# A change to a kernel

A Trainium2 kernel in Tile for eight cores. Each change is traced through the code before it is run; then its result is given, and at the end why.

## The reference

~~~python
import numpy as np
import jax
import jax.numpy as jnp
def _softmax(x, axis=-1):
    return jax.nn.softmax(x, axis=axis)
def _gelu(x):
    return jax.nn.gelu(x, approximate=True)
def _silu(x):
    return jax.nn.silu(x)
def _sigmoid(x):
    return jax.nn.sigmoid(x)
def _layernorm(x, axis=-1, eps=1e-05):
    m = jnp.mean(x, axis=axis, keepdims=True)
    v = jnp.var(x, axis=axis, keepdims=True)
    return (x - m) / jnp.sqrt(v + eps)
def _scatter_add(tgt, idx, src, axis=0):
    return tgt.at[idx].add(src)
def _segment_sum(src, seg, n):
    return jax.ops.segment_sum(src, seg, n)
kernel_name = 'mk_prb_d1_jaxref_r8_b42707'
def setup_float32(seed: int=0):
    np.random.seed(seed)
    _w = jnp.asarray
    def _L0_attn_setup():
        import jax, jax.numpy as jnp
        import numpy as np
        B, T, D, R = (4, 256, 128, 32)
        key = jax.random.key(0)
        kx, ku = jax.random.split(key)
        x = jax.random.normal(kx, (B, T, D), dtype=jnp.float32)
        U = jax.random.normal(ku, (D, R), dtype=jnp.float32) * 0.05
        return {'x': x, 'U': U}
    _L0_attn_in = _L0_attn_setup()
    def _L0_ffn_setup():
        import jax, jax.numpy as jnp
        import numpy as np
        B, S, H = (4, 256, 128)
        E, K = (8, 2)
        I_R, I_S = (4 * H, 8 * H)
        CAP_FACTOR = 1.25
        SCALE = 1.0
        key = jax.random.key(0)
        ks = jax.random.split(key, 9)
        std = 0.02
        return {'x': jax.random.normal(ks[0], (B, S, H), jnp.float32), 'router_w': std * jax.random.normal(ks[1], (E, H), jnp.float32), 'rg': std * jax.random.normal(ks[2], (E, H, I_R), jnp.float32), 'ru': std * jax.random.normal(ks[3], (E, H, I_R), jnp.float32), 'rd': std * jax.random.normal(ks[4], (E, I_R, H), jnp.float32), 'sg': std * jax.random.normal(ks[5], (H, I_S), jnp.float32), 'su': std * jax.random.normal(ks[6], (H, I_S), jnp.float32), 'sd': std * jax.random.normal(ks[7], (I_S, H), jnp.float32)}
    _L0_ffn_in = _L0_ffn_setup()
    _d = {'L0_attn_x': _L0_attn_in['x'], 'L0_attn_U': _L0_attn_in['U'], 'L0_ffn_router_w': _L0_ffn_in['router_w'], 'L0_ffn_rg': _L0_ffn_in['rg'], 'L0_ffn_ru': _L0_ffn_in['ru'], 'L0_ffn_rd': _L0_ffn_in['rd'], 'L0_ffn_sg': _L0_ffn_in['sg'], 'L0_ffn_su': _L0_ffn_in['su'], 'L0_ffn_sd': _L0_ffn_in['sd']}
    _x0 = _d['L0_attn_x']
    _d['L0_attn_x'] = jax.random.normal(jax.random.fold_in(jax.random.key(0), 1), (4, 512, 128), dtype=_x0.dtype)
    del _x0
    return _d
def reference_float32(L0_attn_x, L0_attn_U, L0_ffn_router_w, L0_ffn_rg, L0_ffn_ru, L0_ffn_rd, L0_ffn_sg, L0_ffn_su, L0_ffn_sd):
    def _L0_attn_ref(x, U):
        import jax, jax.numpy as jnp
        import numpy as np
        B, T, D, R = (4, 256, 128, 32)
        y = jnp.einsum('btd,dr->btr', x, U)
        n = jnp.sum(y * y, axis=-1)
        cross = jnp.einsum('btr,bjr->btj', y, y)
        dist_sq = n[:, :, None] + n[:, None, :] - 2.0 * cross
        attn = jax.nn.softmax(-dist_sq, axis=-1)
        return jnp.einsum('btj,bjd->btd', attn, x)
    def _L0_ffn_ref(x, router_w, rg, ru, rd, sg, su, sd):
        import jax, jax.numpy as jnp
        import numpy as np
        B, S, H = (4, 256, 128)
        E, K = (8, 2)
        I_R, I_S = (4 * H, 8 * H)
        CAP_FACTOR = 1.25
        SCALE = 1.0
        b, s, h = x.shape
        T = b * s
        capacity = max(int(CAP_FACTOR * T / E), 1)
        xf = x.reshape(T, h)
        eps = jnp.finfo(x.dtype).eps
        xn = xf * jax.lax.rsqrt(jnp.mean(xf * xf, axis=-1, keepdims=True) + eps)
        logits = xn @ router_w.T
        probs = jax.nn.softmax(logits, axis=-1)
        topk_p, topk_i = jax.lax.top_k(probs, K)
        rw = topk_p / jnp.sum(topk_p, axis=-1, keepdims=True)
        one_hot = jax.nn.one_hot(topk_i, E, dtype=x.dtype)
        mask = one_hot.sum(1)
        wdense = (one_hot * rw[..., None]).sum(1)
        sel = mask.T.astype(bool)
        order = jnp.argsort(~sel, axis=1, stable=True)
        dispatch = order[:, :capacity]
        count = sel.sum(axis=1)
        valid = (jnp.arange(capacity)[None, :] < count[:, None]).astype(x.dtype)
        xg = xf[dispatch]
        gate = jax.nn.silu(jnp.einsum('ech,ehi->eci', xg, rg))
        up = jnp.einsum('ech,ehi->eci', xg, ru)
        eout = jnp.einsum('eci,eih->ech', gate * up, rd)
        w = jnp.take_along_axis(wdense.T, dispatch, axis=1)
        contrib = eout * (w * valid)[..., None]
        routed = jnp.zeros_like(xf).at[dispatch.reshape(-1)].add(contrib.reshape(-1, h))
        shared = jax.nn.silu(x @ sg) * (x @ su) @ sd
        return shared + SCALE * routed.reshape(b, s, h)
    x = L0_attn_x
    xn = _layernorm(x, axis=-1)
    x = x + _L0_attn_ref(xn, L0_attn_U) + _L0_ffn_ref(xn, L0_ffn_router_w, L0_ffn_rg, L0_ffn_ru, L0_ffn_rd, L0_ffn_sg, L0_ffn_su, L0_ffn_sd)
    return x
_drawn_inputs = setup_float32
def setup_float32(seed=0):
    import zlib
    import numpy as np
    out = dict(_drawn_inputs(seed))
    spreads = {}
    factors = {'L0_attn_U': 8.0,
     'L0_ffn_router_w': 8.0,
     'L0_ffn_rg': 8.0,
     'L0_ffn_ru': 8.0,
     'L0_ffn_rd': 8.0,
     'L0_ffn_sg': 6.802,
     'L0_ffn_su': 6.762,
     'L0_ffn_sd': 6.765}
    for name, (base, spread) in spreads.items():
        noise = np.random.default_rng([zlib.crc32(name.encode()), seed]).standard_normal(out[name].shape)
        drawn = base * np.exp(spread * noise) if base else spread * noise
        out[name] = jnp.asarray(drawn.astype(out[name].dtype))
    for name, factor in factors.items():
        out[name] = (out[name] * factor).astype(out[name].dtype)
    return out
def setup_inputs():
    return {k: jnp.asarray(v).astype(jnp.bfloat16) for k, v in setup_float32(0).items()}
def reference(**inputs):
    out = reference_float32(**{k: v.astype(jnp.float32) for k, v in inputs.items()})
    return jax.tree.map(lambda v: v.astype(jnp.bfloat16), out)
~~~

## The kernel

This version passes the check below.

~~~python
import concourse.bass as bass
from concourse import mybir
A = mybir.AluOpType
F = mybir.ActivationFunctionType
AX = mybir.AxisListType
BF = mybir.dt.bfloat16
FH = mybir.dt.float16
FP = mybir.dt.float32
ENG = mybir.EngineType
CAP = 320
CHUNKS = [(0, 128), (128, 128), (256, 64)]
BIG = 1024.0
OFFMAX = 400.0
LN_EPS = 1e-5
RMS_EPS = 1.1920928955078125e-07
NR = 132
def input_shard_spec():
    return {
        "L0_attn_x": (("core_a", "core_b"), "hbm", None),
        "L0_ffn_rg": (("core_a", "core_b", "hbm"), None, None),
        "L0_ffn_ru": (("core_a", "core_b", "hbm"), None, None),
        "L0_ffn_rd": (("core_a", "core_b", "hbm"), None, None),
    }
def kernel(tc, ins, outs):
    nc = tc.nc
    with (
        tc.sbuf_pool(name="sb", bufs=1) as sb,
        tc.psum_pool(name="ps", bufs=1) as ps,
        tc.manual_schedule(engines={ENG.PE, ENG.Activation, ENG.DVE, ENG.Pool, ENG.SP}),
    ):
        body(tc, nc, sb, ps, ins, outs)
def body(tc, nc, sb, ps, ins, outs):
    V, G, T, SC = nc.vector, nc.gpsimd, nc.tensor, nc.scalar
    x_d = ins["L0_attn_x"][:, :, :].rearrange("a t h -> (a t) h")
    out_d = outs[0][:, :, :].flatten_outer_dims().rearrange("(r i q j) h -> i q r (j h)", r=8, i=2, j=2)
    def S(shape, dtype, name):
        return sb.tile(shape, dtype, name=name)
    def P(shape, dtype, name, bank):
        return ps.tile(shape, dtype, name=name, tag=bank, bufs=1)
    x = S([128, 2, 128], BF, "x")
    nc.sync.dma_start(out=x[:], in_=x_d.rearrange("(i p) h -> p i h", i=2))
    SC.preload_act_table(F.Sqrt)
    rwt = S([128, 8], BF, "rwt")
    with nc.allow_non_contiguous_dma("2 KB"):
        SC.dma_start(out=rwt[:], in_=ins["L0_ffn_router_w"][:, :].rearrange("e h -> h e"))
    rg = S([128, 512], BF, "rg")
    nc.sync.dma_start(out=rg[:], in_=ins["L0_ffn_rg"][:, :, :].rearrange("e h i -> h (e i)"))
    ru = S([128, 512], BF, "ru")
    nc.sync.dma_start(out=ru[:], in_=ins["L0_ffn_ru"][:, :, :].rearrange("e h i -> h (e i)"))
    sg = S([128, 1024], BF, "sg")
    nc.sync.dma_start(out=sg[:], in_=ins["L0_ffn_sg"][:, :])
    su = S([128, 1024], BF, "su")
    nc.sync.dma_start(out=su[:], in_=ins["L0_ffn_su"][:, :])
    u = S([128, 32], BF, "u")
    nc.sync.dma_start(out=u[:], in_=ins["L0_attn_U"][:, :])
    rd = S([128, 4, 128], BF, "rd")
    sd = S([128, 8, 128], BF, "sd")
    ones_b = S([128, 128], BF, "ones_b")
    V.memset(ones_b[:], 1.0)
    wz = S([128, 512], BF, "wz")
    V.memset(wz[:], 0.0)
    xw_all = S([128, 8, 2 * NR], BF, "xw_all")
    V.memset(xw_all[:].rearrange("p r (i f) -> p r i f", i=2)[:, :, :, 1:2], 1.0)
    kq_all = S([128, 8, 256], BF, "kq_all")
    kq_all = S([32, 8, 256], BF, "kq_all")
    pid_v = V.partition_id()
    ident = S([128, 128], BF, "ident")
    G.affine_select(out=ident[:], in_=ones_b[:], pattern=[[-1, 128]], compare_op=A.is_equal,
                    fill=0.0, base=0, channel_multiplier=1)
    tri_i = S([128, 128], BF, "tri_i")
    G.affine_select(out=tri_i[:], in_=ones_b[:], pattern=[[1, 128]], compare_op=A.is_ge,
                    fill=0.0, base=0, channel_multiplier=-1)
    rot = S([128, 128], BF, "rot")
    G.affine_select(out=rot[:], in_=ones_b[:], pattern=[[-1, 128]], compare_op=A.is_equal,
                    fill=0.0, base=-1, channel_multiplier=1)
    G.affine_select(out=rot[:, 0:127], in_=rot[:, 0:127], pattern=[[0, 127]], compare_op=A.is_ge,
                    fill=-1.0, base=-1, channel_multiplier=1)
    pint = S([128, 1], mybir.dt.int32, "pint")
    G.iota(pint[:], [[0, 1]], base=0, channel_multiplier=1)
    tri_b = S([128, 128], BF, "tri_b")
    V.scalar_tensor_tensor(tri_b[:], ident[:], BIG - 1.0, tri_i[:], A.mult, A.add)
    V.tensor_scalar(pint[:], pint[:], 15, None, A.bitwise_and)
    eps2 = S([128, 2], FP, "eps2")
    V.memset(eps2[:, 0:1], LN_EPS)
    V.memset(eps2[:, 1:2], RMS_EPS * LN_EPS)
    before = S([128, 16, 16], BF, "before")
    V.memset(before[:, 8:16], 0.0)
    cap16 = S([128, 16], FP, "cap16")
    V.memset(cap16[:], float(CAP))
    offi = S([128, 17], mybir.dt.int32, "offi")
    V.memset(offi[:, 0:1], 0)
    ks = S([128, 512], BF, "ks")
    qt = S([128, 256], BF, "qt")
    SC.copy(qt[:], wz[:, 0:256])
    SC.copy(ks[:], wz[:])
    SC.activation(ks[32:64], wz[32:64], F.Copy, bias=-1.0)
    xgb = S([128, 256], BF, "xgb")
    V.memset(xgb[:, 192:256], 0.0)
    eh = [S([128, 4, 128], BF, f"eh{k}") for k in range(3)]
    V.memset(eh[2][:, :, 64:128], 0.0)
    pwarm = P([128, 512], FP, "pwarm", "b")
    def warm(n, cols=128):
        for _ in range(n):
            T.matmul(pwarm[:, 0:cols], lhsT=ones_b[:], rhs=wz[:, 0:cols], start=True, stop=True)
    msg = S([128, 32], BF, "msg")
    msg_all = S([128, 8, 32], BF, "msg_all")
    xw = S([128, 2 * NR], BF, "xw")
    xn = xw[:].rearrange("p (i f) -> p i f", i=2)
    xn_all = xw_all[:].rearrange("p r (i f) -> p r i f", i=2)
    cw = S([128, 16], BF, "cw")
    cw_all = S([128, 8, 16], BF, "cw_all")
    nk = S([128, 2], FP, "nk")
    nk_all = S([128, 8, 2], FP, "nk_all")
    eo = [S([n, 128], BF, f"eo{k}") for k, (_, n) in enumerate(CHUNKS)]
    eo_all = [S([128, n // 16, 128], BF, f"eo_all{k}") for k, (_, n) in enumerate(CHUNKS)]
    fin = S([128, 2, 128], BF, "fin")
    fin_d = S([128, 8, 2, 128], BF, "fin_d")
    pf = S([128, 1], FP, "pf")
    V.tensor_copy(pf[:], pint[:])
    pid_t = T.partition_id()
    warm(2, 384)
    warm(1, 256)
    shared = [msg_all[:], xw_all[:], cw_all[:], kq_all[:], nk_all[:]] + [t[:] for t in eo_all] + [fin_d[0:64], fin_d[64:128]]
    with tc.collective(replica_groups=[list(range(8))], shared_outs=shared, sems=11) as cc:
        s_msg, s_xa, s_xb, s_xc, s_kq, s_nk, s_e0, s_e1, s_e2, s_f0, s_f1 = cc.sems
        s_e = [s_e0, s_e1, s_e2]
        iota_c = S([128, 128, 4], BF, "iota_c")
        G.iota(iota_c[:], [[1, 128], [0, 4]], base=1, channel_multiplier=0,
               allow_small_or_imprecise_dtypes=True)
        cidx = S([128, 20], FP, "cidx")
        G.iota(cidx[:], [[16, 20]], base=int(BIG), channel_multiplier=0, allow_small_or_imprecise_dtypes=True)
        em = S([128, 2, 8], BF, "em")
        G.affine_select(out=em[:], in_=ones_b[:, 0:16].rearrange("p (i e) -> p i e", i=2), pattern=[[0, 2], [-16, 8]],
                        compare_op=A.is_ge, fill=0.0, base=0, channel_multiplier=1)
        G.affine_select(out=em[:], in_=em[:], pattern=[[0, 2], [16, 8]],
                        compare_op=A.is_ge, fill=0.0, base=15, channel_multiplier=-1)
        def bcast(dst, src, sem):
            n = cc.remote_dma_broadcast_einops(dst, src, remote_sem=sem, repeat="R p f -> S p R f")
            cc.wait_inc(sem, n, acquire=[dst])
        pxt = P([128, 2, 128], BF, "pxt", "g0")
        for i in range(2):
            T.transpose(pxt[:, i], x[:, i], ident[:])
        warm(2)
        pws = P([128, 8], FP, "pws", "g2")
        T.matmul(pws[:], lhsT=ones_b[:], rhs=rwt[:], start=True, stop=True)
        xt = S([128, 2, 128], BF, "xt")
        SC.copy(xt[:], pxt[:])
        warm(2)
        st = S([128, 2, 6], FP, "st")
        mv = S([128, 2, 2], FP, "mv")
        for i in range(2):
            V.bn_stats(st[:, i], x[:, i])
        for i in range(2):
            V.bn_aggr(mv[:, i], st[:, i])
        sq = S([128, 4], FP, "sq")
        SC.activation(sq[:, 0:2], mv[:, :, 1], F.Sqrt, bias=eps2[:, 0:1])
        SC.activation(sq[:, 2:4], mv[:, :, 1], F.Sqrt, scale=1.0 + RMS_EPS, bias=eps2[:, 1:2])
        SC.preload_act_table(F.Silu)
        rs = S([128, 4], FP, "rs")
        pl = P([128, 2, 8], FP, "pl", "a")
        for i in range(2):
            T.matmul(pl[:, i], lhsT=xt[:, i], rhs=rwt[:], start=True, stop=True)
        warm(1)
        prg = P([128, 512], FP, "prg", "s0")
        T.matmul(prg[:], lhsT=rot[:], rhs=rg[:], start=True, stop=True)
        pru = P([128, 512], FP, "pru", "s1")
        T.matmul(pru[:], lhsT=rot[:], rhs=ru[:], start=True, stop=True)
        corr = S([128, 2, 8], FP, "corr")
        V.tensor_tensor(corr[:], pws[:].unsqueeze(1).to_broadcast([128, 2, 8]),
                        mv[:, :, 0:1].to_broadcast([128, 2, 8]), A.mult)
        lg = S([128, 2, 8], FP, "lg")
        m8 = S([128, 2, 8], FP, "m8")
        def layernorm(i):
            V.tensor_scalar(xn[:, i, 2:130], x[:, i], mv[:, i, 0:1], rs[:, i:i + 1], A.subtract, A.mult)
        V.reciprocal(rs[:, 0:2], sq[:, 0:2])
        V.tensor_tensor(lg[:], pl[:], corr[:], A.subtract)
        layernorm(0)
        bcast(xw_all[:, :, 2:130], xw[:, 2:130], s_xa)
        for i in range(2):
            V.max(m8[:, i], lg[:, i])
        V.reciprocal(rs[:, 2:4], sq[:, 2:4])
        sel = S([128, 2, 8], BF, "sel")
        V.tensor_tensor(sel[:], lg[:], m8[:, :, 1:2].to_broadcast([128, 2, 8]), A.is_ge)
        pp = P([128, 2, 8], FP, "pp", "g3")
        T.matmul(pp[:], lhsT=tri_i[:], rhs=sel[:], start=True, stop=True)
        pc = P([128, 16], FP, "pc", "g2")
        T.matmul(pc[:], lhsT=ones_b[:], rhs=sel[:].rearrange("p i e -> p (i e)"), start=True, stop=True)
        sm = S([128, 2], FP, "sm")
        zb = S([128, 2], FP, "zb")
        V.tensor_tensor(sm[:], m8[:, :, 0], m8[:, :, 1], A.add)
        layernorm(1)
        V.scalar_tensor_tensor(zb[:], sm[:], -0.5, rs[:, 2:4], A.mult, A.mult)
        V.tensor_tensor(msg[:, 0:16].rearrange("p (i e) -> p i e", i=2), pp[:], sel[:], A.mult)
        V.tensor_copy(msg[:, 16:32], pc[:])
        bcast(msg_all[:], msg[:], s_msg)
        bcast(xw_all[:, :, NR + 2:NR + 130], xw[:, NR + 2:NR + 130], s_xb)
        pxn = P([128, 2, 128], BF, "pxn", "g1")
        for i in range(2):
            T.transpose(pxn[:, i], xn[:, i, 2:130], ident[:])
        xnt = S([128, 256], BF, "xnt")
        V.tensor_copy(xnt[:], pxn[:].rearrange("p i t -> p (i t)"))
        pk = P([128, 256], FP, "pk", "a")
        rep = S([128, 2, 8, 16], BF, "rep")
        V.tensor_copy(rep[:], sel[:].unsqueeze(3).to_broadcast([128, 2, 8, 16]))
        reps = [rep[:, i].rearrange("p e b -> p (e b)") for i in range(2)]
        th = S([128, 2, 8], FP, "th")
        for i in range(2):
            SC.activation(th[:, i], lg[:, i], F.Tanh, scale=rs[:, 2 + i:3 + i], bias=zb[:, i:i + 1])
        V.tensor_scalar(cw[:], th[:].rearrange("p i e -> p (i e)"), 0.5, 0.5, A.mult, A.add)
        V.memset(rd[:, 0, 0:1], 0.0)
        bcast(cw_all[:], cw[:], s_xc)
        G.tensor_scalar(cidx[:], cidx[:], pf[:], None, A.add)
        G.tensor_copy(before[:, 0:8], em[:].rearrange("p i e -> p (i e)").unsqueeze(1).to_broadcast([128, 8, 16]))
        pid_g = G.partition_id()
        nc.sync.dma_start(out=rd[:], in_=ins["L0_ffn_rd"][:, :, :].rearrange("e (p k) h -> p (e k) h", k=4))
        nc.sync.dma_start(out=sd[:], in_=ins["L0_ffn_sd"][:, :].rearrange("(p k) h -> p k h", k=8))
        hs = [S([128, 2, 256], BF, f"hs{c}") for c in range(4)]
        sgs = [S([128, 2, 256], BF, f"sgs{c}") for c in range(4)]
        pus, pgs = [None] * 4, [None] * 4
        def shared_g(c, bank, js=(0, 1)):
            if 0 in js:
                pgs[c] = P([128, 2, 256], FP, f"pg{c}", bank)
            for j in js:
                T.matmul(pgs[c][:, j], lhsT=sg[:, 2 * c + j::8], rhs=xnt[:], start=True, stop=True)
        def shared_u(c, bank, js=(0, 1)):
            if 0 in js:
                pus[c] = P([128, 2, 256], FP, f"pu{c}", bank)
            for j in js:
                T.matmul(pus[c][:, j], lhsT=su[:, 2 * c + j::8], rhs=xnt[:], start=True, stop=True)
        def shared_silu(c):
            SC.activation(sgs[c][:], pgs[c][:], F.Silu)
        def shared_up(c):
            sus = S([128, 2, 256], BF, f"sus{c}")
            SC.copy(sus[:], pus[c][:])
            pus[c] = sus
        def shared_mult(c, eng):
            eng.tensor_tensor(hs[c][:], sgs[c][:], pus[c][:], A.mult)
        pyb = P([128, 320], FP, "pyb", "b")
        py, pyt = pyb[0:32, 0:256], pyb[:, 256:320].rearrange("p (i d) -> p i d", i=2)
        T.matmul(py, lhsT=u[:], rhs=xnt[:], start=True, stop=True)
        for i in range(2):
            T.matmul(pyt[:, i], lhsT=xnt[:, i * 128:(i + 1) * 128], rhs=u[:], start=True, stop=True)
        T.matmul(pk[:, 0:128], lhsT=reps[0], rhs=tri_b[:], start=True, stop=True)
        T.matmul(pk[:, 128:256], lhsT=reps[0], rhs=ones_b[:], start=True, stop=False)
        T.matmul(pk[:, 128:256], lhsT=reps[1], rhs=tri_b[:], start=False, stop=True)
        shared_g(0, "g0")
        rgd = S([128, 512], BF, "rgd")
        SC.copy(rgd[:], prg[:])
        SC.copy(qt[0:32], py)
        yt = S([128, 2, 32], BF, "yt")
        SC.copy(yt[:], pyt)
        SC.activation(qt[32:64], py, F.Square, scale=0.5 ** 0.5)
        shared_silu(0)
        shared_u(0, "g1")
        shared_up(0)
        shared_g(1, "g2")
        shared_silu(1)
        shared_u(1, "g3")
        shared_up(1)
        qc = S([128, 2, 8, 2], BF, "qc")
        for j in (1, 0):
            V.tensor_copy(qc[:, j], msg_all[:].rearrange("p r (k i e) -> p k r i e", k=2, i=2)[:, j, :, :, bass.ds(pid_v, 1)]
                          .rearrange("p r i o -> p r (i o)"))
        V.tensor_tensor_scan(offi[:, 1:17], qc[:, 1].rearrange("p r i -> p (r i)"), cap16[:], 0.0, A.add, A.min)
        oh = S([128, 128, 16], BF, "oh")
        def dispatch_onehot(h):
            V.tensor_tensor(oh[:, :, 4 * h:4 * h + 4], iota_c[:],
                            qc[:, 0, 2 * h:2 * h + 2].rearrange("p r i -> p (r i)").unsqueeze(1).to_broadcast([128, 128, 4]),
                            A.is_equal)
        dispatch_onehot(0)
        V.tensor_copy(xn_all[:, :, :, 130], cw_all[:].rearrange("p r (i e) -> p r i e", i=2)
                      [:, :, :, bass.ds(pid_v, 1)].rearrange("p r i o -> p r (i o)"))
        dispatch_onehot(1)
        dispatch_onehot(2)
        posx = S([128, 4, 256], FH, "posx")
        V.tensor_copy(posx[:, 0], pk[:])
        dispatch_onehot(3)
        shared_u(2, "b", (0,))
        pxg = P([128, CAP + 128], FP, "pxg", "s0")
        T.matmul(pxg[:], lhsT=ones_b[:], rhs=wz[:, 0:CAP + 128], start=True, stop=False)
        _, first = nc.values_load_multi_w_load_instructions(
            offi[0:1, 0:16], engines=(ENG.PE,), min_val=0, max_val=CAP,
            skip_runtime_bounds_check_because="sums of counts, capped by the min above")
        bcast(kq_all[:], qt[0:32], s_kq)
        ysq = S([128, 2, 32], FP, "ysq")
        G.tensor_tensor(ysq[:], yt[:], yt[:], A.mult)
        kb_g = (pid_g // 2) * 2
        shared_mult(0, G)
        G.tensor_copy(ks[0:32], kq_all[:, bass.ds(kb_g, 2)].rearrange("p r t -> p (r t)"))
        shared_mult(1, G)
        rud = S([128, 512], BF, "rud")
        V.tensor_copy(rud[:], pru[:])
        thr = S([128, 20], FP, "thr")
        V.tensor_reduce(nk[:], ysq[:], AX.X, A.add, negate=True)
        cnt = S([128, 8, 16], FP, "cnt")
        off = S([128, 1], FP, "off")
        V.scalar_tensor_tensor(cnt[:], msg_all[:, :, 16:32], 1.0, before[:, bass.ds(8 - pid_v, 8)], A.mult, A.mult,
                               accum_out=off[:])
        V.tensor_scalar(off[:], off[:], OFFMAX, -1.0, A.min, A.mult)
        for g in range(1, 4):
            V.tensor_scalar(posx[:, g], posx[:, 0], -32.0 * g, None, A.add)
        V.tensor_scalar(thr[:], cidx[:], off[:], None, A.add)
        bcast(nk_all[:], nk[:], s_nk)
        for t in range(16):
            T.matmul(pxg[:, bass.ds(first[t], 128)], lhsT=xn_all[:, t // 2, t % 2, 3:131], rhs=oh[:, :, t],
                     start=False, stop=(t == 15))
            if t == 3:
                shared_u(2, "b", (1,))
            if t in (5, 7):
                shared_g(3, "g0", (t // 7,))
            if t in (9, 11):
                shared_g(2, "a", (t // 11,))
            if t == 13:
                shared_u(3, "g1", (0,))
        shared_u(3, "g1", (1,))
        shared_up(2)
        xga = S([128, 128], BF, "xga")
        xgt = [xga[:], xgb[:, 0:128], xgb[:, 128:192]]
        SC.copy(xga[:], pxg[:, 0:128])
        V.tensor_copy(xgb[:, 0:192], pxg[:, 128:320])
        shared_silu(2)
        shared_mult(2, G)
        nb = S([128, 4], FP, "nb")
        G.tensor_copy(nb[:].rearrange("p (r i) -> p r i", i=2), nk_all[:, bass.ds(kb_g, 2)])
        eg = [S([128, 4, n], BF, f"eg{k}") for k, (_, n) in enumerate(CHUNKS)]
        wv = S([128, 3], FP, "wv")
        pe, peg, peu = [None] * 3, [None] * 3, [None] * 3
        def gate_up(k, bg, bu):
            c0, n = CHUNKS[k]
            if bg == bu:
                both = P([128, 2, 4, n], FP, f"pegu{k}", bg)
                peg[k], peu[k] = both[:, 0], both[:, 1]
            else:
                peg[k] = P([128, 4, n], FP, f"peg{k}", bg)[:]
                peu[k] = P([128, 4, n], FP, f"peu{k}", bu)[:]
            for j in range(4):
                T.matmul(peg[k][:, j], lhsT=rgd[:, j::4], rhs=xgt[k], start=True, stop=True)
            for j in range(4):
                T.matmul(peu[k][:, j], lhsT=rud[:, j::4], rhs=xgt[k], start=True, stop=True)
        def silu(k):
            SC.activation(eg[k][:], peg[k], F.Silu)
        def mult(k):
            V.tensor_tensor(eh[k][:, :, 0:CHUNKS[k][1]], eg[k][:], peu[k], A.mult)
        def weights():
            for k in range(3):
                T.matmul(pw[:, k:k + 1], lhsT=(xga[:], xgb[:, 0:128], xgb[:, 128:256])[k], rhs=ident[:, 127:128],
                         start=True, stop=True)
        def down(k, bank):
            n = CHUNKS[k][1]
            pe[k] = P([128, 128], FP, f"pe{k}", bank)
            for j in range(4):
                T.matmul(pe[k][:], lhsT=eh[k][:, j], rhs=rd[:, j], start=(j == 0), stop=(j == 3))
        def send(k):
            n = CHUNKS[k][1]
            if k < 2:
                V.tensor_scalar(eo[k][:], pe[k][:], wv[:, k:k + 1], None, A.mult)
            else:
                SC.activation(eo[k][:], pe[k][0:n], F.Copy, scale=wv[0:n, k:k + 1])
            m = cc.remote_dma_broadcast_einops(eo_all[k][:], eo[k][:], remote_sem=s_e[k],
                                               repeat="R (a b) f -> S (R b) a f", sizes={"b": 16})
            cc.wait_inc(s_e[k], m, acquire=[eo_all[k][:]])
        po = [None, None]
        def shared_down(ks, tiles):
            for i in tiles:
                if 0 in ks:
                    po[i] = P([128, 128], FP, f"po{i}", ("b", "a")[i])
                for k in ks:
                    T.matmul(po[i][:], lhsT=hs[k // 2][:, k % 2, 128 * i:128 * i + 128], rhs=sd[:, k], start=(k == 0), stop=False)
        kb = (pid_t // 2) * 2
        pr = S([128, 4, 256], BF, "pr")
        pscs = []
        def scores(c, bank):
            psc = P([128, 2, 256], FP, f"psc{c}", bank)
            for j in range(2):
                T.matmul(psc[:, j], lhsT=ks[:, (2 * c + j) * 128:(2 * c + j + 1) * 128], rhs=qt[:], start=True, stop=True)
            pscs.append(psc)
        def attn_exp(c, j):
            SC.activation(pr[:, 2 * c + j], pscs[c][:, j], F.Exp, scale=2.0, bias=nb[:, 2 * c + j:2 * c + j + 1])
        gate_up(0, "g2", "g3")
        pw = P([128, 3], FP, "pw", "s1")
        silu(0)
        gate_up(1, "a", "s0")
        weights()
        mult(0)
        V.tensor_copy(wv[:], pw[:])
        shared_down(range(4), (0,))
        gate_up(2, "g2", "g2")
        silu(1)
        silu(2)
        shared_silu(3)
        shared_up(3)
        shared_mult(3, G)
        SC.preload_act_table(F.Exp)
        mult(1)
        down(0, "s1")
        send(0)
        shared_down(range(4), (1,))
        mult(2)
        down(1, "s0")
        send(1)
        scores(0, "g0")
        scores(1, "s1")
        down(2, "g3")
        attn_exp(0, 0)
        send(2)
        attn_exp(0, 1)
        attn_exp(1, 0)
        attn_exp(1, 1)
        shared_down(range(4, 8), (0, 1))
        gk = [S([128, n // 16, 256], BF, f"gk{k}") for k, (_, n) in enumerate(CHUNKS)]
        def combine_onehot(k):
            c0, n = CHUNKS[k]
            for j in range(2):
                V.tensor_scalar(gk[k][:, j::2], posx[:, 0:n // 32], thr[:, c0 // 16 + j:c0 // 16 + j + 1], None, A.is_equal)
        def combine(k, i):
            na = CHUNKS[k][1] // 16
            for a in range(na):
                T.matmul(po[i][:], lhsT=gk[k][:, a, 128 * i:128 * i + 128], rhs=eo_all[k][:, a], start=False,
                         stop=(k == 2 and a == na - 1))
        for k in range(3):
            combine_onehot(k)
        combine(0, 0)
        combine(0, 1)
        pav = P([128, 2, 129], FP, "pav", "g2")
        for i in range(2):
            for j in range(4):
                T.matmul(pav[:, i], lhsT=pr[:, j, 128 * i:128 * i + 128],
                         rhs=xn_all[:, bass.ds(kb + j // 2, 1), j % 2, 1:130].rearrange("p r h -> p (r h)"),
                         start=(j == 0), stop=(j == 3))
        for i in range(2):
            combine(1, i)
            combine(2, i)
        rinv = S([128, 2], FP, "rinv")
        av = S([128, 2, 128], FP, "av")
        V.reciprocal(rinv[:], pav[:, :, 0])
        for i in range(2):
            V.scalar_tensor_tensor(av[:, i], pav[:, i, 1:129], rinv[:, i:i + 1], x[:, i], A.mult, A.add)
        for i in range(2):
            V.tensor_tensor(fin[:, i], av[:, i], po[i][:], A.add)
            dst = fin_d[64 * i:64 * i + 64]
            n = cc.remote_dma_broadcast_einops(dst, fin[:, i], remote_sem=(s_f0, s_f1)[i], repeat="R (q j) f -> S q R j f", sizes={"j": 2})
            cc.wait_inc((s_f0, s_f1)[i], n, acquire=[dst])
    for i in range(2):
        nc.sync.dma_start(out=out_d[i], in_=fin_d[64 * i:64 * i + 64].rearrange("q r j h -> q r (j h)"))
~~~

## The check

Each version is built for the chip and then run in the instruction-level simulator with its race detector on. The run must end, and the outputs must be finite and agree with the reference within bounds. A version can fail by a data race, a semaphore race, a deadlock, NaN or inf, wrong values, a read of memory that it has not written, or a refusal by the build. The simulator fills memory that was never written with NaN and refuses most reads of bytes that still belong to an earlier tile. Tile gives a tile its slot at its first write; tiles of one tag take their slots in the order in which the code first writes them, while other ready work may be reordered; a deadlock over slots is found when the kernel is built. The race detector takes semaphore waits and drains, with what follows from them, as order. Queue order serves between TensorE's matmuls and transposes, except in the row-tile case below; on another engine it does not order a compute instruction's write after an earlier compute instruction's read, whatever the distance. It also counts as data races, when nothing orders them, two engines on one PSUM bank and 32-partition quadrant, reads included; two matmuls from different row tiles of one tiling mode into one bank and quadrant; and two Pool instructions in which different Q7 cores both read or both write the same 16 partitions, the cores being counted from each operand's start partition. A wait on an engine's compute instruction covers its earlier compute instructions. Most reads of SBUF or PSUM bytes last written under another tensor's name are refused, padding included.

## Change 1, to the kernel above

~~~diff
--- before.py
+++ after.py
@@ -8,7 +8,7 @@
 FP = mybir.dt.float32
 ENG = mybir.EngineType
 CAP = 320
-CHUNKS = [(0, 128), (128, 128), (256, 64)]
+CHUNKS = [(0, 64), (64, 128), (192, 128)]
 BIG = 1024.0
 OFFMAX = 400.0
 LN_EPS = 1e-5
@@ -94,10 +94,10 @@
     SC.copy(qt[:], wz[:, 0:256])
     SC.copy(ks[:], wz[:])
     SC.activation(ks[32:64], wz[32:64], F.Copy, bias=-1.0)
-    xgb = S([128, 256], BF, "xgb")
-    V.memset(xgb[:, 192:256], 0.0)
+    xga = S([128, 128], BF, "xga")
+    V.memset(xga[:, 64:128], 0.0)
     eh = [S([128, 4, 128], BF, f"eh{k}") for k in range(3)]
-    V.memset(eh[2][:, :, 64:128], 0.0)
+    V.memset(eh[0][:, :, 64:128], 0.0)
     pwarm = P([128, 512], FP, "pwarm", "b")
     def warm(n, cols=128):
         for _ in range(n):
@@ -207,13 +207,10 @@
         for i in range(2):
             SC.activation(th[:, i], lg[:, i], F.Tanh, scale=rs[:, 2 + i:3 + i], bias=zb[:, i:i + 1])
         V.tensor_scalar(cw[:], th[:].rearrange("p i e -> p (i e)"), 0.5, 0.5, A.mult, A.add)
-        V.memset(rd[:, 0, 0:1], 0.0)
         bcast(cw_all[:], cw[:], s_xc)
         G.tensor_scalar(cidx[:], cidx[:], pf[:], None, A.add)
         G.tensor_copy(before[:, 0:8], em[:].rearrange("p i e -> p (i e)").unsqueeze(1).to_broadcast([128, 8, 16]))
         pid_g = G.partition_id()
-        nc.sync.dma_start(out=rd[:], in_=ins["L0_ffn_rd"][:, :, :].rearrange("e (p k) h -> p (e k) h", k=4))
-        nc.sync.dma_start(out=sd[:], in_=ins["L0_ffn_sd"][:, :].rearrange("(p k) h -> p k h", k=8))
         hs = [S([128, 2, 256], BF, f"hs{c}") for c in range(4)]
         sgs = [S([128, 2, 256], BF, f"sgs{c}") for c in range(4)]
         pus, pgs = [None] * 4, [None] * 4
@@ -256,7 +253,6 @@
         shared_g(1, "g2")
         shared_silu(1)
         shared_u(1, "g3")
-        shared_up(1)
         qc = S([128, 2, 8, 2], BF, "qc")
         for j in (1, 0):
             V.tensor_copy(qc[:, j], msg_all[:].rearrange("p r (k i e) -> p k r i e", k=2, i=2)[:, j, :, :, bass.ds(pid_v, 1)]
@@ -268,16 +264,18 @@
                             qc[:, 0, 2 * h:2 * h + 2].rearrange("p r i -> p (r i)").unsqueeze(1).to_broadcast([128, 128, 4]),
                             A.is_equal)
         dispatch_onehot(0)
+        pxg = P([128, CAP + 128], FP, "pxg", "s0")
+        T.matmul(pxg[:], lhsT=ones_b[:], rhs=wz[:, 0:CAP + 128], start=True, stop=False)
+        T.matmul(pxg[:, CAP + 127:], lhsT=xn_all[:, 0, 0, 2:130], rhs=ones_b[:, 0:1], start=False, stop=False)
         V.tensor_copy(xn_all[:, :, :, 130], cw_all[:].rearrange("p r (i e) -> p r i e", i=2)
                       [:, :, :, bass.ds(pid_v, 1)].rearrange("p r i o -> p r (i o)"))
-        dispatch_onehot(1)
-        dispatch_onehot(2)
+        V.memset(rd[:, 0, 0:1], 0.0)
+        nc.sync.dma_start(out=rd[:], in_=ins["L0_ffn_rd"][:, :, :].rearrange("e (p k) h -> p (e k) h", k=4))
+        nc.sync.dma_start(out=sd[:], in_=ins["L0_ffn_sd"][:, :].rearrange("(p k) h -> p k h", k=8))
+        for h in range(1, 4):
+            dispatch_onehot(h)
         posx = S([128, 4, 256], FH, "posx")
         V.tensor_copy(posx[:, 0], pk[:])
-        dispatch_onehot(3)
-        shared_u(2, "b", (0,))
-        pxg = P([128, CAP + 128], FP, "pxg", "s0")
-        T.matmul(pxg[:], lhsT=ones_b[:], rhs=wz[:, 0:CAP + 128], start=True, stop=False)
         _, first = nc.values_load_multi_w_load_instructions(
             offi[0:1, 0:16], engines=(ENG.PE,), min_val=0, max_val=CAP,
             skip_runtime_bounds_check_because="sums of counts, capped by the min above")
@@ -287,20 +285,17 @@
         kb_g = (pid_g // 2) * 2
         shared_mult(0, G)
         G.tensor_copy(ks[0:32], kq_all[:, bass.ds(kb_g, 2)].rearrange("p r t -> p (r t)"))
-        shared_mult(1, G)
         rud = S([128, 512], BF, "rud")
         V.tensor_copy(rud[:], pru[:])
-        thr = S([128, 20], FP, "thr")
-        V.tensor_reduce(nk[:], ysq[:], AX.X, A.add, negate=True)
+        def shift_keys(g):
+            V.tensor_scalar(posx[:, g], posx[:, 0], -32.0 * g, None, A.add)
+        shift_keys(1)
+        shift_keys(2)
         cnt = S([128, 8, 16], FP, "cnt")
         off = S([128, 1], FP, "off")
-        V.scalar_tensor_tensor(cnt[:], msg_all[:, :, 16:32], 1.0, before[:, bass.ds(8 - pid_v, 8)], A.mult, A.mult,
-                               accum_out=off[:])
-        V.tensor_scalar(off[:], off[:], OFFMAX, -1.0, A.min, A.mult)
-        for g in range(1, 4):
-            V.tensor_scalar(posx[:, g], posx[:, 0], -32.0 * g, None, A.add)
-        V.tensor_scalar(thr[:], cidx[:], off[:], None, A.add)
-        bcast(nk_all[:], nk[:], s_nk)
+        thr = S([128, 20], FP, "thr")
+        shared_u(2, "b", (0,))
+        T.matmul(pxg[:, CAP + 127:], lhsT=xn_all[:, 0, 1, 2:130], rhs=ones_b[:, 0:1], start=False, stop=False)
         for t in range(16):
             T.matmul(pxg[:, bass.ds(first[t], 128)], lhsT=xn_all[:, t // 2, t % 2, 3:131], rhs=oh[:, :, t],
                      start=False, stop=(t == 15))
@@ -308,20 +303,18 @@
                 shared_u(2, "b", (1,))
             if t in (5, 7):
                 shared_g(3, "g0", (t // 7,))
-            if t in (9, 11):
-                shared_g(2, "a", (t // 11,))
-            if t == 13:
-                shared_u(3, "g1", (0,))
-        shared_u(3, "g1", (1,))
+            if t in (10, 13):
+                shared_g(2, "a", (t // 13,))
+        shared_u(3, "g1")
         shared_up(2)
-        xga = S([128, 128], BF, "xga")
-        xgt = [xga[:], xgb[:, 0:128], xgb[:, 128:192]]
-        SC.copy(xga[:], pxg[:, 0:128])
-        V.tensor_copy(xgb[:, 0:192], pxg[:, 128:320])
+        shared_silu(3)
+        xgb = S([128, 256], BF, "xgb")
+        xgt = [xga[:, 0:64], xgb[:, 0:128], xgb[:, 128:256]]
+        SC.copy(xga[:, 0:64], pxg[:, 0:64])
+        V.tensor_copy(xgb[:], pxg[:, 64:320])
         shared_silu(2)
+        shared_mult(1, V)
         shared_mult(2, G)
-        nb = S([128, 4], FP, "nb")
-        G.tensor_copy(nb[:].rearrange("p (r i) -> p r i", i=2), nk_all[:, bass.ds(kb_g, 2)])
         eg = [S([128, 4, n], BF, f"eg{k}") for k, (_, n) in enumerate(CHUNKS)]
         wv = S([128, 3], FP, "wv")
         pe, peg, peu = [None] * 3, [None] * 3, [None] * 3
@@ -352,7 +345,7 @@
                 T.matmul(pe[k][:], lhsT=eh[k][:, j], rhs=rd[:, j], start=(j == 0), stop=(j == 3))
         def send(k):
             n = CHUNKS[k][1]
-            if k < 2:
+            if k == 2:
                 V.tensor_scalar(eo[k][:], pe[k][:], wv[:, k:k + 1], None, A.mult)
             else:
                 SC.activation(eo[k][:], pe[k][0:n], F.Copy, scale=wv[0:n, k:k + 1])
@@ -360,11 +353,11 @@
                                                repeat="R (a b) f -> S (R b) a f", sizes={"b": 16})
             cc.wait_inc(s_e[k], m, acquire=[eo_all[k][:]])
         po = [None, None]
-        def shared_down(ks, tiles):
+        def shared_down(steps, tiles):
             for i in tiles:
-                if 0 in ks:
+                if 0 in steps:
                     po[i] = P([128, 128], FP, f"po{i}", ("b", "a")[i])
-                for k in ks:
+                for k in steps:
                     T.matmul(po[i][:], lhsT=hs[k // 2][:, k % 2, 128 * i:128 * i + 128], rhs=sd[:, k], start=(k == 0), stop=False)
         kb = (pid_t // 2) * 2
         pr = S([128, 4, 256], BF, "pr")
@@ -376,37 +369,40 @@
             pscs.append(psc)
         def attn_exp(c, j):
             SC.activation(pr[:, 2 * c + j], pscs[c][:, j], F.Exp, scale=2.0, bias=nb[:, 2 * c + j:2 * c + j + 1])
-        gate_up(0, "g2", "g3")
-        pw = P([128, 3], FP, "pw", "s1")
+        pw = P([128, 3], FP, "pw", "g3")
+        gate_up(0, "g2", "b")
         silu(0)
-        gate_up(1, "a", "s0")
+        mult(0)
+        gate_up(1, "g0", "s0")
+        silu(1)
         weights()
-        mult(0)
         V.tensor_copy(wv[:], pw[:])
-        shared_down(range(4), (0,))
-        gate_up(2, "g2", "g2")
-        silu(1)
+        V.scalar_tensor_tensor(cnt[:], msg_all[:, :, 16:32], 1.0, before[:, bass.ds(8 - pid_v, 8)], A.mult, A.mult,
+                               accum_out=off[:])
+        gate_up(2, "a", "s1")
+        shared_up(3)
+        mult(1)
+        V.tensor_reduce(nk[:], ysq[:], AX.X, A.add, negate=True)
+        V.tensor_scalar(off[:], off[:], OFFMAX, -1.0, A.min, A.mult)
+        bcast(nk_all[:], nk[:], s_nk)
+        shift_keys(3)
+        V.tensor_scalar(thr[:], cidx[:], off[:], None, A.add)
+        down(0, "g2")
+        send(0)
         silu(2)
-        shared_silu(3)
-        shared_up(3)
         shared_mult(3, G)
+        scores(0, "g0")
+        scores(1, "g1")
+        down(1, "g3")
+        send(1)
         SC.preload_act_table(F.Exp)
-        mult(1)
-        down(0, "s1")
-        send(0)
-        shared_down(range(4), (1,))
-        mult(2)
-        down(1, "s0")
-        send(1)
-        scores(0, "g0")
-        scores(1, "s1")
-        down(2, "g3")
-        attn_exp(0, 0)
-        send(2)
-        attn_exp(0, 1)
-        attn_exp(1, 0)
-        attn_exp(1, 1)
-        shared_down(range(4, 8), (0, 1))
+        nb = S([128, 4], FP, "nb")
+        G.tensor_copy(nb[:].rearrange("p (r i) -> p r i", i=2), nk_all[:, bass.ds(kb_g, 2)])
+        shared_down(range(6), (0, 1))
+        shared_down(range(6, 8), (0, 1))
+        for c in range(2):
+            for j in range(2):
+                attn_exp(c, j)
         gk = [S([128, n // 16, 256], BF, f"gk{k}") for k, (_, n) in enumerate(CHUNKS)]
         def combine_onehot(k):
             c0, n = CHUNKS[k]
@@ -417,25 +413,27 @@
             for a in range(na):
                 T.matmul(po[i][:], lhsT=gk[k][:, a, 128 * i:128 * i + 128], rhs=eo_all[k][:, a], start=False,
                          stop=(k == 2 and a == na - 1))
-        for k in range(3):
-            combine_onehot(k)
+        combine_onehot(0)
+        mult(2)
+        down(2, "s0")
+        combine_onehot(1)
+        send(2)
+        combine_onehot(2)
         combine(0, 0)
         combine(0, 1)
-        pav = P([128, 2, 129], FP, "pav", "g2")
-        for i in range(2):
+        combine(1, 0)
+        combine(1, 1)
+        rinv = S([128, 2], FP, "rinv")
+        av = S([128, 2, 128], FP, "av")
+        for i in range(2):
+            pav = P([128, 129], FP, f"pav{i}", ("g2", "g3")[i])
             for j in range(4):
-                T.matmul(pav[:, i], lhsT=pr[:, j, 128 * i:128 * i + 128],
+                T.matmul(pav[:], lhsT=pr[:, j, 128 * i:128 * i + 128],
                          rhs=xn_all[:, bass.ds(kb + j // 2, 1), j % 2, 1:130].rearrange("p r h -> p (r h)"),
                          start=(j == 0), stop=(j == 3))
-        for i in range(2):
-            combine(1, i)
             combine(2, i)
-        rinv = S([128, 2], FP, "rinv")
-        av = S([128, 2, 128], FP, "av")
-        V.reciprocal(rinv[:], pav[:, :, 0])
-        for i in range(2):
-            V.scalar_tensor_tensor(av[:, i], pav[:, i, 1:129], rinv[:, i:i + 1], x[:, i], A.mult, A.add)
-        for i in range(2):
+            V.reciprocal(rinv[:, i:i + 1], pav[:, 0:1])
+            V.scalar_tensor_tensor(av[:, i], pav[:, 1:129], rinv[:, i:i + 1], x[:, i], A.mult, A.add)
             V.tensor_tensor(fin[:, i], av[:, i], po[i][:], A.add)
             dst = fin_d[64 * i:64 * i + 64]
             n = cc.remote_dma_broadcast_einops(dst, fin[:, i], remote_sem=(s_f0, s_f1)[i], repeat="R (q j) f -> S q R j f", sizes={"j": 2})
~~~

### Trace

1. Hunks in order.
 - CHUNKS becomes (0,64),(64,128),(192,128).
 - `xga` is made early and its columns 64:128 zeroed; the zeroed part of `eh` moves from `eh[2]` to `eh[0]`.
 - The `rd` memset and the `rd`/`sd` loads move behind the `xn_all[..., 130]` copy.
 - `shared_up(1)` goes, so `pus[1]` stays in PSUM bank g3.
 - `pxg` (s0) is opened earlier, with two extra one-column matmuls at `CAP + 127`.
 - `shared_mult(1, ...)` moves from G to V; `nk`, `off`, `thr`, `nb` and shift 3 move later.
 - The shared matmuls inside the t loop move; `shared_silu(3)` goes ahead of the `pxg` copies.
 - `send` uses V for k == 2, SC otherwise; `ks` is renamed `steps` in `shared_down`.
 - Tail: new banks for `pw`, gate/up, down, scores; `pav` split over g2 and g3; combines reordered.

2. Chunk arithmetic. 64+128+128 = 320, the ranges touch without gaps. `combine_onehot(k)` takes `gk[k][:, j::2]` and `posx[:, 0:n // 32]`: for k=0, 4 slots, 2 per j, and posx 0:2; for k=1 and k=2, 8 slots, 4 per j, and posx 0:4. The `thr` columns are c0//16+j = 0,1; 4,5; 12,13, all below 20. A match in a=2g+j means pos = BIG - off + c0 + 16a + p%16. `eo_all` is laid out by "R (a b) f -> S (R b) a f" with b=16, so partition 16R+b, slot a holds chunk row 16a+b. They agree. `eo_all[0]` is [128, 4, 128] from a [64, 128] source, consistent.

3. Is any half of a chunk operand unwritten? `V.memset(xga[:, 64:128], 0.0)` and `SC.copy(xga[:, 0:64], pxg[:, 0:64])` fill xga; `V.tensor_copy(xgb[:], pxg[:, 64:320])` fills all 256 columns. `weights()` reads xga[:], xgb 0:128, 128:256: written. `down(0)` reads `eh[0][:, j]` at 128 columns: `mult(0)` writes 0:64 and the memset 64:128. `eh[2]` is now written whole, since CHUNKS[2][1] is 128.

4. The new matmuls: `pxg[:, CAP + 127:]` is column 447 of 448, output [128,1], lhsT 128 columns, rhs `ones_b[:, 0:1]`. The opening matmul covers 0:448 with start=True, so the bits are set and these accumulate in column 447. Does anyone read 447? The evacuation stops at 320, so no. Their lhsT is xn_all columns 2:130, delivered by the first broadcast (s_xa) for i=0 and by the second (s_xb) for i=1, each acquired before. V writes column 130, outside 2:130. The reads 3:131 in the t loop come after that copy in the code.

5. t loop. t=3: pu2 j=1. t=5,7: t//7 gives 0,1. t=10,13: t//13 gives 0,1. So `pg2` and `pg3` are created at their j=0. Both halves of pu3 follow by default js. Each is in a bank other than s0, so the open `pxg` group keeps its bits.

6. Bank a before pg2: its holder is `pk`, last read by `V.tensor_copy(posx[:, 0], pk[:])`, printed ahead of the loop. Opening `pxg` early in s0 needs `prg` read: `SC.copy(rgd[:], prg[:])` is earlier. Bank b before pu2: pyb is read by SC before it.

7. Could a slot cycle arise in the tail? Each tag is followed.
 - b: pu2 (read by shared_up(2)), peu0 (mult(0)), po0.
 - a: pg2 (shared_silu(2)), peg2 (silu(2)), po1. `silu(2)` is printed before `shared_down(range(6), (0, 1))`.
 - g0: pg3 (shared_silu(3), moved ahead of the copies), peg1 (silu(1)), psc0.
 - g1: pu3 (shared_up(3)), psc1; shared_up(3) precedes scores(1).
 - g2: pg1 (shared_silu(1)), peg0 (silu(0)), pe0 (send(0)), pav0.
 - g3: pu1 (`shared_mult(1, V)`), pw (wv copy), pe1 (send(1)), pav1.
 - s0: pxg, peu1 (mult(1)), pe2 (send(2)).
 - s1: pru (rud copy), peu2 (mult(2)).
 Every last reader is printed before the next tile's first write. With the engines in code order, all waits point backwards.

8. `pus[1]` without its copy: `hs[1] = sgs[1] * pus[1]` now runs on V with one PSUM input. The Trainium skill's PSUM page bars GpSimd from PSUM and lets a VectorE instruction take one PSUM tensor. Leaving it on G would have been illegal; the diff removes that G call. G's remaining mults, 0, 2 and 3, each have a `shared_up` beforehand: 0 early, 2 after the loop, 3 after `gate_up(2, ...)`.

9. Two engines on one bank: `pxg` is read by SC (0:64) and V (64:320). It is one tile, so Tile serializes the pair within a tensor. The gate and up of chunk 2 no longer share a tile. For the other banks the slot handover orders the engines.

10. po groups: start only at k==0 in `range(6)`; steps 6,7 and combines 0, 1, 2 use start=False. `combine(2, i)` is last for each i and carries stop. No other tile opens in b or a after po0/po1, so no start clears their bits. pav0 and pav1 are in g2 and g3, separate from po.

11. Late values. `off` is accumulated, then clamped, then used in `thr`, all on V in that order, before `combine_onehot(0)`. `shift_keys(3)` precedes `combine_onehot(1)`. `nb` is assigned before the first `attn_exp` call, so the closure finds it; it reads nk_all after the nk broadcast. `gk`, `wv`, `eg` keep single names; the second `xga` allocation is removed.

12. Cross-core waiting: is any broadcast held behind a wait that needs it? kq is sent before `ks[0:32]` is copied; nk before `nb`; send(0), send(1), send(2) all before combine(0). The moved `rd` load waits for a V memset behind the cw_all copy, and the cw broadcast is printed before that. The queue that issues the broadcasts is not shown, but code order holds on any of them. Each semaphore still has one broadcast and one wait.

13. `rd` and `sd` loads: rd is memset at column 0 by V, then loaded whole; `down(0)` is the first reader. The semaphore for it follows from Tile's dependency on rd. sd is first read in shared_down, later still.

14. ScalarE tables: Silu uses are shared_silu(0..3), silu(0..2); the last, silu(2), comes before `SC.preload_act_table(F.Exp)`. After it only Exp runs on SC. The Copy in send(0) and send(1) is ahead of the preload, and the Trainium skill's ScalarE page puts copy in every set. `SC.activation(eo[k][:], pe[k][0:n], ..., scale=wv[0:n, k:k + 1])` has matching 64 or 128 partitions; `send(2)` on V has 128 on both sides.

15. Final loop: `V.reciprocal(rinv[:, i:i + 1], pav[:, 0:1])` takes the ones column, since rhs 1:130 starts at the ones at index 1. `av` has one PSUM input, `fin` one (po). The shapes [128,128] agree.

16. Weighing: no fault found. The riskiest new access is `pus[1]` left in g3 until V's multiply, with `pw` next in that bank; it closes because `shared_mult(1, V)` is printed before `weights()`. Second is the column-447 matmul, closed by the evacuation ending at 320. The forecast is a pass, with the remaining doubt in the unseen collective helpers.

Verdict before the run: it passes the check (chance of passing: 88 in 100).

### Result

The version passed the check.

## Why change 1 passed

A near version gave wrong values:

~~~text
AssertionError: relative error 2.673380e-02 > 2e-2
assert 0.02673380275681842 < 0.02
~~~

From that version to this one:

~~~diff
--- before.py
+++ after.py
@@ -212,6 +212,4 @@
         G.tensor_copy(before[:, 0:8], em[:].rearrange("p i e -> p (i e)").unsqueeze(1).to_broadcast([128, 8, 16]))
         pid_g = G.partition_id()
-        nc.sync.dma_start(out=rd[:], in_=ins["L0_ffn_rd"][:, :, :].rearrange("e (p k) h -> p (e k) h", k=4))
-        nc.sync.dma_start(out=sd[:], in_=ins["L0_ffn_sd"][:, :].rearrange("(p k) h -> p k h", k=8))
         hs = [S([128, 2, 256], BF, f"hs{c}") for c in range(4)]
         sgs = [S([128, 2, 256], BF, f"sgs{c}") for c in range(4)]
@@ -273,4 +271,6 @@
                       [:, :, :, bass.ds(pid_v, 1)].rearrange("p r i o -> p r (i o)"))
         V.memset(rd[:, 0, 0:1], 0.0)
+        nc.sync.dma_start(out=rd[:], in_=ins["L0_ffn_rd"][:, :, :].rearrange("e (p k) h -> p (e k) h", k=4))
+        nc.sync.dma_start(out=sd[:], in_=ins["L0_ffn_sd"][:, :].rearrange("(p k) h -> p k h", k=8))
         for h in range(1, 4):
             dispatch_onehot(h)
~~~

The easiest thing to break was the order of two writes to `rd`. `V.memset(rd[:, 0, 0:1], 0.0)` supplies no needed value. It writes one column so that the whole-tile load `nc.sync.dma_start(out=rd[:], ...)`, printed behind it, has to wait for the Vector engine. Tile orders two overlapping writes to one tile as the code prints them, so the load must come second and replace the zeros.

The change moves memset and loads together behind the `xn_all[:, :, :, 130]` copy. `rd` is therefore fully loaded when `down(0)` reads `rd[:, j]`.

The near version has the memset at the new place but both loads at the old one, ahead of it. There the load lands first and the memset then clears element 0 of `rd[:, 0]` in all 128 partitions. In `down`, step j=0 then adds nothing to output column 0, so that column loses 128 of its 512 products for every routed row.

Those writes are ordered and finite, so no race or NaN arises, only `relative error 2.673380e-02 > 2e-2`. The message names no tensor; the moved loads are the only difference. `sd` has no memset, so its move alone explains nothing. The rule comes from the code and Tile's write ordering.

On a chip. No chip run of this version is shown, and a pass in the simulator leaves that open.

The trace in hindsight. The forecast was right. Step 13 decided it: "rd is memset at column 0 by V, then loaded whole" is exactly the order that the near version reverses. The slot chains of step 7, the chunk columns 0,1; 4,5; 12,13 of step 2 and the column-447 bound of step 4 hold on recount. Step 16 ranked `pus[1]` and column 447 as riskiest and left the `rd` order out, although step 13 had closed it. Step 12 rested partly on broadcast queues that are not printed; the pass settles that doubt for the simulator only.

To carry over. When a small memset serves only to delay a load of the same tile, check after any move that the load is still printed behind the memset; otherwise the fill overwrites loaded data without any race being reported.
